# A change to a kernel

A Trainium2 kernel in raw Bass. Each change is traced through the code before it is run; then its result is given, and at the end why.

## The inputs

From the reference program:

~~~python
kernel_name = 'mk_dlrm_tower_d1_rec_r8_8e6c21'
~~~

The reference program's inputs, by name, type and shape:

~~~text
r_dense_features: float32 [2048, 128]
ids: int32 [2048, 26]
tbl_0: float32 [12500, 128]
tbl_1: float32 [1250, 128]
tbl_2: float32 [12500, 128]
tbl_3: float32 [125000, 128]
tbl_4: float32 [12500, 128]
tbl_5: float32 [12500, 128]
tbl_6: float32 [1000, 128]
tbl_7: float32 [1250, 128]
tbl_8: float32 [1250, 128]
tbl_9: float32 [1000, 128]
tbl_10: float32 [1250, 128]
tbl_11: float32 [12500, 128]
tbl_12: float32 [1250, 128]
tbl_13: float32 [12500, 128]
tbl_14: float32 [12500, 128]
tbl_15: float32 [1000, 128]
tbl_16: float32 [1000, 128]
tbl_17: float32 [1000, 128]
tbl_18: float32 [1000, 128]
tbl_19: float32 [12500, 128]
tbl_20: float32 [1000, 128]
tbl_21: float32 [1250, 128]
tbl_22: float32 [1000, 128]
tbl_23: float32 [1250, 128]
tbl_24: float32 [1250, 128]
tbl_25: float32 [1000, 128]
W_top1: float32 [607, 512]
b_top1: float32 [512]
W_top2: float32 [512, 256]
b_top2: float32 [256]
W_top3: float32 [256, 1]
~~~

## The kernel

This version passes the check below. Parts that the changes do not touch are left out, as marked.

~~~python
from collections import namedtuple
from contextlib import ExitStack
import concourse.bass as bass
from concourse import mybir
F32 = mybir.dt.float32
F32R = mybir.dt.float32r
I32 = mybir.dt.int32
ALU = mybir.AluOpType
ACT = mybir.ActivationFunctionType
P = 128
LOOKED_UP = (6, 9, 15, 16, 17, 18, 20, 22, 25)
GATHERED = tuple(f for f in range(26) if f not in LOOKED_UP)
FEATURES = 1 + len(GATHERED) + len(LOOKED_UP)
ROWS = 1 + len(GATHERED)
LOOKUPS = len(LOOKED_UP)
PAIRS = FEATURES * (FEATURES - 1) // 2
LATER = FEATURES - 1
BANK = 512
TILES = 4
CHUNK_COUNT = 4
HALF = TILES // 2
CHUNK = TILES * P
GROUP = 4
GROUPS = P // GROUP
TALL = GROUP * FEATURES
QUAD = 32
ACROSS = (GROUP - 1) * QUAD + QUAD - 4
TURN = BANK // P
TURNS = -(-ROWS // TURN)
UNIT = 8
UNITS = GROUPS // UNIT
COLS_TURNS = -(-LATER // TURN)
K_PAIRS = 3
PK = PAIRS // K_PAIRS
K1 = 1 + K_PAIRS
K_ROWS = 8
HOTS = LOOKUPS * K_ROWS
H1_SLOTS = 2
HOT_SLOTS = 4
ID_SLOTS = 2
ID_BANKS = 1
FIRST_TILES = (0, 1, TILES)
RING_ROWS = 44
RING_TILES = 3
FETCHED = {9: 17, 12: 17, 15: 17}
FETCH_STEP = 8
FETCHES = len(FETCHED) * P // FETCH_STEP
FETCHES_A_CHUNK = 12
LATE = 6
LATE_BLOCKS = {("columns", 6): 4, ("pairs", 2): 4, **{("layer1", n): 4 for n in range(4)}}
BLOCKS = {("unit", 0, 1): 2, ("unit", 0, 2): 3, ("unit", 0, 3): 3, **{("unit", 1, u): 4 for u in range(UNITS)},
          **{("unit", t, u): 3 for t in (2, 3) for u in range(UNITS)}, **LATE_BLOCKS}
assert sum(BLOCKS.values()) == HOTS and sum(n for step, n in BLOCKS.items() if step[0] == "unit") == LATE * K_ROWS
STEPS = ([("unit", t, u) for t in range(TILES) for u in range(UNITS)] + [("columns", g) for g in range(COLS_TURNS)]
         + [("pairs", k) for k in range(K_PAIRS)] + [("layer1", n) for n in range(4)])
LAYER2_AFTER = ((), (0,), (), (1, 2))
FIRST_TURNS = {(5, 3): (0,), (5, 7): (1,), (7, 1): (2,), (7, 5): (3,), (8, 1): (4,)}
DMA = 16
SPREAD = 112
Part = namedtuple("Part", "n first tiles at")
CHUNKS = [Part(n, n * TILES, TILES, 0) for n in range(CHUNK_COUNT)]
LAST, CLOSING = CHUNKS[-1], CHUNKS[-2]
EARLY = Part(LAST.n, LAST.first, HALF, 0)
FINAL = Part(LAST.n + 1, LAST.first + HALF, HALF, HALF)
PARTS = len(CHUNKS) + 1
def width(part):
    return part.tiles * P
def groups_in(part):
    return part.tiles * GROUPS
def samples_of(part):
    return slice(part.at * P, (part.at + part.tiles) * P)
def offset(row):
    return row * FEATURES - row * (row + 1) // 2
def turn_range(g):
    return g * TURN, min((g + 1) * TURN, ROWS)
def gathers_until(tile, g):
    f0, f1 = turn_range(g)
    return sum(1 for t in range(tile % RING_TILES, tile + 1, RING_TILES) for f in range(max(f0, 1), f1) if FETCHED.get(t) != f)
def turns_before(u):
    return range(-(-u * TURNS // UNITS), min(-(-(u + 1) * TURNS // UNITS), TURNS))
def turns_until(row):
    return row // ROWS * TURNS + row % ROWS // TURN + 1
def blocks_before(step):
    return sum(BLOCKS.get(before, 0) for before in STEPS[:STEPS.index(step)])
def blocks_after(*step):
    return range(blocks_before(step), blocks_before(step) + BLOCKS.get(step, 0))
def hots_after(*step):
    blocks = blocks_after(*step)
    first = 0 if step == ("unit", 0, 0) else min(blocks.start + HOT_SLOTS, HOTS)
    return range(first, min(blocks.stop + HOT_SLOTS, HOTS))
def dlrm_tower(nc, dense, ids, ids_t, tables, w1, b1, w2, b2, w3, out):
    B, D = dense.shape
    H1, H2 = w1.shape[1], w2.shape[1]
    N1, N2 = H1 // P, H2 // P
    tiles = CHUNK_COUNT * TILES
    RK = tables[LOOKED_UP[0]].shape[0] // K_ROWS
# ... lines 97 to 99 left out
    COLS_STEPS = (-(-COLS_TURNS // 2), COLS_TURNS // 2)
    with ExitStack() as ctx:
        def sb(name, shape, dt=F32):
            return ctx.enter_context(nc.sbuf_tensor(name, shape, dt))
        def sem(name):
            return ctx.enter_context(nc.semaphore(name))
        ident = sb("ident", [P, P])
        w1_hi = sb("w1_hi", [P, K1, H1], F32R)
        w1_lo = sb("w1_lo", [P, K1, H1], F32R)
        w2_hi = sb("w2_hi", [P, N1, H2], F32R)
        w2_lo = sb("w2_lo", [P, N1, H2], F32R)
        w3_sb = sb("w3_sb", [P, N2])
        b1_sb = sb("b1_sb", [P, N1])
        b2_sb = sb("b2_sb", [P, N2])
# ... lines 114 to 123 left out
        looked_up = sb("looked_up", [P, LOOKUPS, CHUNK])
        input_hi = sb("input_hi", [P, K1, CHUNK], F32R)
        input_lo = sb("input_lo", [P, K1, CHUNK], F32R)
        y = sb("y", [P, LAST.first])
        gram = sb("gram", [P, TILES * GROUPS, LATER])
        h1_hi = sb("h1_hi", [P, H1_SLOTS, CHUNK], F32R)
        h1_lo = sb("h1_lo", [P, H1_SLOTS, CHUNK], F32R)
        pairs_room = turned[:, (TILES - 1) % 2].rearrange("p i f -> p (i f)")[:, 0:GROUP * PAIRS]
        raw = [room[0:RK, n * K_ROWS * D:(n + 1) * K_ROWS * D]
               for room in (looked_up[:, 0:LOOKUPS - 2].rearrange("p s b -> p (s b)"), turned[:].rearrange("p a i f -> p (a i f)"))
               for n in range(room.shape[1] // (K_ROWS * D))][0:LOOKUPS]
        late_room = gram[:].rearrange("p a f -> p (a f)")
        h2 = late_room[:, TILES * GROUPS * LATER - N2 * CHUNK:TILES * GROUPS * LATER].rearrange("p (n b) -> p n b", n=N2)
        half_room = HALF * GROUPS * LATER
        early_pairs_room = late_room[:, half_room:half_room + GROUP * PAIRS]
        half_h2 = late_room[:, half_room:half_room + N2 * HALF * P].rearrange("p (n b) -> p n b", n=N2)
        last_y = late_room[0:1, half_room + N2 * HALF * P:half_room + N2 * HALF * P + CHUNK]
        w1_raw = late_room[:, 0:K1 * H1].rearrange("p (k n) -> p k n", k=K1)
        w2_raw = late_room[:, K1 * H1:K1 * H1 + N1 * H2]
        fetched_ids = late_room[ACROSS:ACROSS + 1, 0:len(FETCHED) * P].bitcast(I32).rearrange("p (i r) -> p i r", r=P)
        w1_again = looked_up[:, LOOKUPS - 3, :]
        y_rows = table_ids[0:LAST.first, 0, 0:P].bitcast(F32)
        id_rows = table_ids[0:26, 0, 0:CHUNK]
        id_values = table_ids[0:26, 1, 0:CHUNK].bitcast(F32)
        turn_bank = [ctx.enter_context(nc.psum_tensor(f"turn_bank{i}", [P, TURN, P], F32)) for i in range(2)]
        gram_bank = [ctx.enter_context(nc.psum_tensor(f"gram_bank{i}", [P, BANK], F32)) for i in range(2)]
        spare_bank = ctx.enter_context(nc.psum_tensor("spare_bank", [P, BANK], F32))
        row_number = ctx.enter_context(nc.psum_tensor("row_number", [P, BANK], F32))
        late_bank = [ctx.enter_context(nc.psum_tensor(f"late_bank{i}", [P, BANK], F32)) for i in range(2)]
# ... lines 153 to 187 left out
        pairs_turned = sem("pairs_turned")
        pairs_hi_made = sem("pairs_hi_made")
        pairs_split = sem("pairs_split")
        dense_hi_made = sem("dense_hi_made")
        dense_split = sem("dense_split")
        h1_summed = sem("h1_summed")
        h1_made = sem("h1_made")
        h1_hi_made = sem("h1_hi_made")
        h1_split = sem("h1_split")
        h1_used = sem("h1_used")
        h2_summed = sem("h2_summed")
        h2_made = sem("h2_made")
        y_summed = sem("y_summed")
        y_copied = sem("y_copied")
        y_turned = sem("y_turned")
        y_rows_copied = sem("y_rows_copied")
        stored = sem("stored")
        w1_rows = w1[first_pair:first_pair + PAIRS, :].rearrange("(k p) n -> p k n", p=PK)
        weight_loads = [
            (w1_raw[:, 0, :], w1[0:D, :]),
            (w1_raw[0:PK, 1:K1, :], w1_rows),
            (w1_again, w1[dense_again:dense_again + D, :]),
            (w2_raw.rearrange("p (k n) -> p k n", k=N1), w2.rearrange("(k p) n -> p k n", p=P)),
            (w3_sb[:], w3),
            (b1_sb[:], b1),
            (b2_sb[:], b2),
        ]
# ... lines 215 to 217 left out
        whole_turn_bank = [turn_bank[i][:].rearrange("p f b -> p (f b)") for i in range(2)]
        whole_cols_bank = [*whole_turn_bank, *free_bank, whole_turn_bank[0], free_bank[0]]
        early_cols_bank = [spare_bank[:], row_number[:], late_bank[1][:], *free_bank[0:2], spare_bank[:], row_number[:]]
        final_cols_bank = [spare_bank[:], row_number[:], whole_turn_bank[0], *free_bank[0:2], spare_bank[:], row_number[:]]
        whole_pairs_bank = free_bank
        half_pairs_bank = [bank[:, 0:HALF * P] for bank in (gram_bank[1], spare_bank, row_number)]
        shared_h1_bank = [late_bank[n % 2][:] for n in range(N1)]
        final_h1_bank = [late_bank[0][:], late_bank[1][:], whole_turn_bank[1], free_bank[0]]
        whole_h2_bank = [free_bank[2], free_bank[0]]
        closing_h2_bank = [free_bank[2], row_number[:]]
        half_h2_bank = [spare_bank[:], row_number[:]]
        y_bank = late_bank[0][:, 0:TILES]
        y_rows_bank = late_bank[1][0:LAST.first, 0:P]
        last_y_bank = whole_turn_bank[0][0:1]
        assert len(whole_cols_bank) == len(early_cols_bank) == len(final_cols_bank) == COLS_TURNS and len(half_h2_bank) == N2 and len(LAYER2_AFTER) == N1
        def pairs_of(part):
            room = early_pairs_room if part is EARLY else pairs_room
            return room[0:groups_in(part)].rearrange("p (q f) -> p q f", q=GROUP)
        def cols_bank(part, g):
            if part.tiles == TILES:
                return whole_cols_bank[g][0:groups_in(part)]
            return (early_cols_bank if part is EARLY else final_cols_bank)[g][0:groups_in(part)]
        def h1_bank(part, n):
            return (final_h1_bank if part is FINAL else shared_h1_bank)[n][:, 0:width(part)]
        def h1_slot(h1, part, n):
            if part.tiles == TILES:
                return h1[:, n % H1_SLOTS, :]
            return h1[:, n // 2, n % 2 * width(part):(n % 2 + 1) * width(part)]
        def dense_parts_ahead(part):
            return 3 if part is FINAL else 2
        def pairs_bank(part, k):
            return (whole_pairs_bank if part.tiles == TILES else half_pairs_bank)[k][0:PK]
        def h2_bank(part, n):
            if part is CLOSING:
                return closing_h2_bank[n]
            return (whole_h2_bank if part.tiles == TILES else half_h2_bank)[n][:, 0:width(part)]
        def h2_of(part, n):
            return h2[:, n] if part.tiles == TILES else half_h2[:, n]
        def h2_order(part):
            return range(N2 - 1, -1, -1) if part.tiles == TILES else range(N2)
        def copy_products(engine, chunk, n):
            mine = int(engine is nc.scalar)
            copy = nc.scalar.copy if mine else nc.vector.tensor_copy
            if chunk.n == 0 and n < 2:
                engine.wait_ge(w2_lo_made, 1)
                engine.wait_ge(w1_lo_made, K1)
            engine.wait_ge(gram_done, chunk.first * UNITS + n + 1)
            of = gram_bank[mine][0:ACROSS, 0:UNIT * LATER].rearrange("p (k f) -> p k f", k=UNIT)
            room = n % (HALF * UNITS) if chunk is LAST else n
            copy(gram[0:ACROSS, room * UNIT:(room + 1) * UNIT, :], of).then_inc(gram_copied[mine], 1)
        def copy_cols(engine, part, g):
            copy = nc.scalar.copy if g % 2 else nc.vector.tensor_copy
            if g < 2:
                engine.wait_ge(dense_split, TILES + part.first + part.tiles)
            engine.wait_ge(cols_turned, part.n * COLS_TURNS + g + 1)
            for i in range(g * TURN, min((g + 1) * TURN, LATER)):
                of = cols_bank(part, g)[:, i % TURN * P:(i % TURN + 1) * P].rearrange("p (q f) -> p q f", q=GROUP)
                last = copy(pairs_of(part)[:, :, offset(i):offset(i + 1)], of[:, :, i + 1:FEATURES])
            last.then_inc(cols_copied[g % 2], 1)
        def copy_rows(engine, chunk, t, turns):
            copy = nc.scalar.copy if engine is nc.scalar else nc.vector.tensor_copy
            for g in turns:
                n = t * TURNS + g
                engine.wait_ge(dense_split, TILES + chunk.first + t - 1)
                engine.wait_ge(rows_turned, chunk.first * TURNS + n + 1)
                f0, f1 = turn_range(g)
                to = turned[:, t % 2].rearrange("p i (q f) -> p f q i", q=GROUP)
                of = turn_bank[n % 2][:, 0:f1 - f0, :].rearrange("p f (q i) -> p f q i", q=GROUP)
                copy(to[:, f0:f1], of).then_inc(rows_copied[n % 2], 1)
        def place_found(engine, chunk, t):
            copy = nc.scalar.copy if engine is nc.scalar else nc.vector.tensor_copy
            placed = first_placed if t == 0 else found_placed
            engine.wait_ge(found_copied, (chunk.n + 2) * LOOKUPS)
            if t >= 2:
                engine.wait_ge(gram_done, (chunk.first + t - 1) * UNITS)
            to = turned[:, t % 2].rearrange("p i (q f) -> p f q i", q=GROUP)[:, ROWS:FEATURES]
            of = looked_up[:, :, t * P:(t + 1) * P].rearrange("p s (q i) -> p s q i", q=GROUP)
            copy(to, of).then_inc(placed, 1)
        def wait_all_rows(engine, turns):
            for i in range(2):
                if (turns + 1 - i) // 2 > 0:
                    engine.wait_ge(rows_copied[i], (turns + 1 - i) // 2)
        def id_bank(s):
            return spare_bank[0:RK, 0:CHUNK]
        def id_slot(s):
            return looked_up[0:RK, LOOKUPS - 2 + (s + 1) % 2, 0:CHUNK]
        def found_bank(chunk, s):
            if chunk.n == 0:
                bank = late_bank[s % 2]
            elif s > LATE:
                bank = gram_bank[1]
            elif s == LATE:
                bank = whole_turn_bank[(s + 1) % 2]
            else:
                bank = (spare_bank, *late_bank)[s % 3]
            return bank[:, 0:width(chunk)]
        def found_before(chunk, s):
            if chunk.n == 0 or s == LATE:
                return s - 2
            return s - (3 if s < LATE else 1)
        def height(k):
            return P if k == 0 else PK
        block = ctx.enter_context(nc.Block())
        @block.sync
        def _(sp):
            def load_dense(n):
                if n >= tiles:
                    return
                if n * ROWS >= RING_ROWS:
                    sp.wait_ge(rows_turned, turns_until(n * ROWS - RING_ROWS))
                sp.dma_start(rows[:, n * ROWS % RING_ROWS, :], dense_tiles[n]).then_inc(dense_loaded[n % RING_TILES], DMA)
            def load_ids(chunk, s):
                lookup = chunk.n * LOOKUPS + s
                sp.wait_ge(one_hot_made, max(lookup - ID_SLOTS + 1, LOOKUPS) * K_ROWS)
                sp.dma_start(table_ids[:, lookup % ID_SLOTS, 0:width(chunk)],
                             ids_t[LOOKED_UP[s], chunk.first * P:(chunk.first + chunk.tiles) * P].partition_broadcast(P)
                             ).then_inc(ids_loaded[s], DMA)
            def load_table(s):
                of = tables[LOOKED_UP[s]].rearrange("(p k) d -> p (k d)", k=K_ROWS)
                sp.dma_start(raw[s][0:SPREAD], of[0:SPREAD]).then_inc(table_loaded[s], DMA)
                sp.dma_start(raw[s][SPREAD:RK], of[SPREAD:RK]).then_inc(table_rest_loaded[s], DMA)
            def store_rows():
                sp.wait_ge(y_rows_copied, 1)
                sp.dma_start(out[0:LAST.first * P, :].rearrange("(n p) o -> n (p o)", p=P), y_rows).then_inc(stored, DMA)
            def store_half(part):
                sp.wait_ge(y_copied, part.n + 2)
                sp.dma_start(out[part.first * P:(part.first + part.tiles) * P, :].rearrange("b n -> n b"),
                             last_y[:, samples_of(part)]).then_inc(stored, DMA)
            def load_index(i):
                first, end = [*FIRST_TILES, tiles][i:i + 2]
                sp.dma_start(index[:, first:end, :], index_tiles[:, first:end, :]).then_inc(index_loaded[i], DMA)
            def load_fetched_ids():
                sp.wait_ge(w2_lo_made, 1)
                sp.wait_ge(w1_lo_made, K1)
                for i, (tile, f) in enumerate(FETCHED.items()):
                    sp.dma_start(fetched_ids[:, i], ids_t[GATHERED[f - 1]:GATHERED[f - 1] + 1, tile * P:(tile + 1) * P]
                                 ).then_inc(fetched_ids_loaded, DMA)
            def fetch_rows(steps):
                for n in steps:
                    i, first = divmod(n * FETCH_STEP, P)
                    table = tables[GATHERED[list(FETCHED.values())[i] - 1]]
                    if n == 0:
                        sp.wait_ge(fetched_ids_loaded, len(FETCHED) * DMA)
                    _, numbers = nc.values_load_multi_w_load_instructions(
                        fetched_ids[0:1, i, first:first + FETCH_STEP], engines=(mybir.EngineType.SP,), min_val=0,
                        max_val=table.shape[0] - 1, skip_runtime_bounds_check_because="they are row numbers of the table")
                    for r, number in enumerate(numbers, first):
                        sp.dma_start(fetched[r:r + 1, i, :], table[bass.ds(number, 1), :]).then_inc(rows_fetched[i], DMA)
            load_index(0)
            sp.dma_start(id_rows, ids_t[:, 0:CHUNK]).then_inc(id_rows_loaded, DMA)
            load_table(0)
            load_dense(0)
# ... lines 370 to 374 left out
            for to, of in weight_loads:
                sp.dma_start(to, of).then_inc(weights_loaded, DMA)
            load_index(2)
            load_dense(2)
# ... lines 379 to 410 left out
            store_half(FINAL)
            sp.wait_ge(stored, 3 * DMA)
        @block.gpsimd
        def _(pool):
# ... lines 415 to 419 left out
            for t in range(tiles):
                if t in FIRST_TILES:
                    pool.wait_ge(index_loaded[FIRST_TILES.index(t)], DMA)
                for n, f in enumerate(GATHERED):
                    if FETCHED.get(t) == n + 1:
# ... lines 425 to 428 left out
                    pool.indirect_dma_start(
                        out=rows[:, row % RING_ROWS, :], out_offset=None, in_=tables[f],
                        in_offset=bass.IndirectOffsetOnAxis(ap=index[:, t, f:f + 1], axis=0),
                    ).then_inc(gathered[t % RING_TILES][(n + 1) // TURN], DMA)
        @block.tensor
        def _(pe):
            def look_up(chunk, blocks):
                for n in blocks:
# ... lines 437 to 441 left out
                    if k == 0 and s == 1:
                        pe.wait_ge(y_copied, max(chunk.n, 1))
                    pe.wait_ge(one_hot_made, chunk.n * HOTS + n + 1)
                    hot = one_hot[:, n % HOT_SLOTS, 0:width(chunk)]
                    bank = found_bank(chunk, s)
                    pe.matmul(bank, table_hi[:, s, k, :], hot, start=k == 0, stop=False)
                    pe.matmul(bank, table_lo[:, s, k, :], hot, start=False, stop=k == K_ROWS - 1).then_inc(one_hot_used, 1)
            def turn_rows(chunk, t, turns):
                tile = chunk.first + t
                i, times = tile % RING_TILES, tile // RING_TILES + 1
                for g in turns:
                    n = t * TURNS + g
                    f0, f1 = turn_range(g)
                    if g == 0:
                        pe.wait_ge(dense_loaded[i], times * DMA)
                    if n < 2 and chunk.n > 0:
                        pe.wait_ge(found_copied, (chunk.n + 1) * LOOKUPS + LATE + n)
                    pe.wait_ge(gathered[i][g], DMA * gathers_until(tile, g))
                    if f0 <= FETCHED.get(tile, -1) < f1:
                        pe.wait_ge(rows_fetched[list(FETCHED).index(tile)], P * DMA)
                    if chunk.first * TURNS + n >= 2:
                        pe.wait_ge(rows_copied[n % 2], (chunk.first * TURNS + n) // 2)
                    for f in range(f0, f1):
# ... lines 465 to 467 left out
                        last = pe.transpose(turn_bank[n % 2][:, f - f0, :], of, ident[:])
                    last.then_inc(rows_turned, 1)
            def products(chunk, t, u):
                if u == 0:
# ... lines 472 to 478 left out
                for k in range(UNIT):
                    for q in range(GROUP):
                        sample = turned[:, t % 2, u * UNIT + k, q * FEATURES:(q + 1) * FEATURES]
                        last = pe.matmul(gram_bank[n % 2][q * QUAD:q * QUAD + FEATURES, k * LATER:(k + 1) * LATER],
                                         sample, sample[:, 0:LATER], start=True, stop=True)
                last.then_inc(gram_done, 1)
            def turn_products(part, g):
                if g == 0:
                    for i in range(2):
                        pe.wait_ge(gram_copied[i], UNITS + (part.first + part.tiles) * UNITS // 2)
                if part.tiles == TILES:
                    if g == 2 and part is not LAST:
                        pe.wait_ge(found_copied, (part.n + 2) * LOOKUPS + LATE - 2)
                    if g >= COLS_TURNS - 2:
                        pe.wait_ge(cols_copied[0], part.n * COLS_STEPS[0] + g - (COLS_TURNS - 2) + 1)
                else:
                    if g == 0:
                        pe.wait_ge(y_rows_copied, 1)
                    if g == 2 and part is FINAL:
                        pe.wait_ge(y_copied, EARLY.n + 2)
                    if g >= COLS_TURNS - 2:
                        pe.wait_ge(cols_copied[g - (COLS_TURNS - 2)], part.n * COLS_STEPS[g - (COLS_TURNS - 2)] + 1)
                for i in range(g * TURN, min((g + 1) * TURN, LATER)):
                    last = pe.transpose(cols_bank(part, g)[:, i % TURN * P:i % TURN * P + ACROSS],
                                        gram[0:ACROSS, 0:groups_in(part), i], ident[0:ACROSS, 0:ACROSS])
                last.then_inc(cols_turned, 1)
            def turn_pairs(part, k):
                high = groups_in(part)
                if k == 0:
                    for i in range(2):
                        pe.wait_ge(cols_copied[i], (part.n + 1) * COLS_STEPS[i])
                to = pairs_bank(part, k).rearrange("p (t q i) -> p q t i", q=GROUP, i=GROUPS)
                for q in range(GROUP):
                    last = pe.transpose(to[:, q], pairs_of(part)[:, q, k * PK:(k + 1) * PK], ident[0:high, 0:high])
                last.then_inc(pairs_turned, 1)
            def add_layer1(part, n, k):
                p, cols = height(k), slice(n * P, (n + 1) * P)
                for w, x in ((w1_hi, input_hi), (w1_hi, input_lo), (w1_lo, input_hi)):
                    last = pe.matmul(h1_bank(part, n), w[0:p, k, cols], x[0:p, k, samples_of(part)],
                                     start=k == 0 and x is input_hi and w is w1_hi, stop=k == K1 - 1 and w is w1_lo)
                return last
            def dense_ahead(part, n):
                if n == 0:
                    if part.n == 0:
                        pe.wait_ge(weights_loaded, len(weight_loads) * DMA)
                        pe.wait_ge(w1_lo_made, K1)
                        pe.wait_ge(w2_lo_made, 1)
                    pe.wait_ge(dense_split, TILES + part.first + part.tiles)
                    if part is not FINAL:
                        pe.wait_ge(y_copied, part.n + 1)
                if part.tiles == TILES:
                    pe.wait_ge(found_copied, (part.n + 2) * LOOKUPS + LATE - 1 + n)
                elif part is EARLY and n == 1:
                    pe.wait_ge(cols_copied[0], part.n * COLS_STEPS[0] + 2)
                elif part is FINAL and n < 2:
                    pe.wait_ge(h1_split, EARLY.n * N1 + n + 3)
                add_layer1(part, n, 0)
            def layer1(part, n):
                if n >= 2 and part is not FINAL:
                    pe.wait_ge(h1_split, part.n * N1 + n - 1)
                for k in range(int(n < dense_parts_ahead(part)), K1):
                    if n == 0:
                        pe.wait_ge(pairs_split, part.n * K_PAIRS + k)
                    last = add_layer1(part, n, k)
                last.then_inc(h1_summed, 1)
            def layer2(part, k):
                pe.wait_ge(h1_split, part.n * N1 + k + 1)
                for n in h2_order(part):
                    for w, x in ((w2_hi, h1_hi), (w2_hi, h1_lo), (w2_lo, h1_hi)):
                        last = pe.matmul(h2_bank(part, n), w[:, k, n * P:(n + 1) * P], h1_slot(x, part, k),
                                         start=k == 0 and x is h1_hi and w is w2_hi, stop=k == N1 - 1 and w is w2_lo)
                    if k == N1 - 1:
                        last.then_inc(h2_summed, 1)
                    elif n == h2_order(part)[-1]:
                        last.then_inc(h1_used, 1)
            def layer3(part):
                pe.wait_ge(h2_made, (part.n + 2) * N2)
                for t in range(part.tiles):
                    for k in range(N2):
                        last = pe.matmul(y_bank[:, t:t + 1], h2_of(part, k)[:, t * P:(t + 1) * P], w3_sb[:, k:k + 1],
                                         start=k == 0, stop=k == N2 - 1)
                last.then_inc(y_summed, 1)
            def half_layer3(part):
                if part is EARLY:
                    wait_all_rows(pe, tiles * TURNS)
                for k in range(N2):
                    pe.wait_ge(h2_made, (part.n + 1) * N2 + k + 1)
                    last = pe.matmul(last_y_bank[:, 0:width(part)], w3_sb[:, k:k + 1], h2_of(part, k), start=k == 0, stop=k == N2 - 1)
                last.then_inc(y_summed, 1)
            def turn_outputs():
                pe.wait_ge(y_copied, LAST.n + 1)
                pe.transpose(y_rows_bank, y[:], ident[:]).then_inc(y_turned, 1)
            def first_products(chunk):
                turn_rows(chunk, 1, turns_before(0))
                if chunk.n > 0:
                    pe.wait_ge(h2_made, (chunk.n + 1) * N2)
                products(chunk, 0, 0)
                if chunk.n > 0:
                    layer3(CHUNKS[chunk.n - 1])
            def work_off(chunk, following):
                first_products(chunk)
                for t in range(TILES):
                    for u in range(int(t == 0), UNITS):
                        if t + 1 < TILES:
                            turn_rows(chunk, t + 1, turns_before(u))
                        products(chunk, t, u)
                        look_up(following, blocks_after("unit", t, u))
                dense_ahead(chunk, 0)
                for g in range(COLS_TURNS):
                    turn_products(chunk, g)
                    if g == COLS_TURNS - 1:
                        pe.wait_ge(cols_copied[1], chunk.n * COLS_STEPS[1] + 1)
                    look_up(following, blocks_after("columns", g))
                for k in range(K_PAIRS):
                    turn_pairs(chunk, k)
                    look_up(following, blocks_after("pairs", k))
                dense_ahead(chunk, 1)
                if chunk is CLOSING:
                    return
                for n in range(N1):
                    layer1(chunk, n)
                    blocks = blocks_after("layer1", n)
                    if n < N1 - 1:
                        look_up(following, blocks)
                    turn_rows(following, 0, (n,))
                    for k in LAYER2_AFTER[n]:
                        layer2(chunk, k)
                turn_rows(following, 0, range(N1, TURNS))
                look_up(following, blocks)
                layer2(chunk, N1 - 1)
            def work_off_last():
# ... lines 610 to 651 left out
                dense_ahead(EARLY, 1)
                pe.wait_ge(pairs_split, EARLY.n * K_PAIRS + 1)
                products(LAST, 2, 1)
                layer1(EARLY, 0)
# ... lines 656 to 668 left out
                turn_rows(LAST, 3, (4,))
                layer2(EARLY, 3)
                products(LAST, 3, 0)
                dense_ahead(FINAL, 2)
                products(LAST, 3, 1)
                half_layer3(EARLY)
                products(LAST, 3, 2)
                products(LAST, 3, 3)
                for g in range(COLS_TURNS):
                    turn_products(FINAL, g)
                for k in range(K_PAIRS):
                    turn_pairs(FINAL, k)
                for n in range(N1):
                    layer1(FINAL, n)
                    for k in LAYER2_AFTER[n]:
                        layer2(FINAL, k)
                layer2(FINAL, N1 - 1)
                half_layer3(FINAL)
            def spread_ids(s):
                if s == 0:
                    pe.wait_ge(ident_made, 2)
                    pe.wait_ge(id_values_made, 1)
                if s >= ID_BANKS:
                    pe.wait_ge(ids_copied, s - ID_BANKS + 1)
                f = LOOKED_UP[s]
                pe.matmul(id_bank(s), ident[0:26, f:f + 1].broadcast_to([26, RK]), id_values,
                          start=True, stop=True).then_inc(ids_spread, 1)
            spread_ids(0)
            spread_ids(1)
# ... lines 698 to 710 left out
        def _(act):
            def copy_found(chunk, blocks):
                for n in blocks:
                    s = n // K_ROWS
                    if n == K_ROWS - 1 and chunk.n > 0:
                        act.wait_ge(first_placed, chunk.n)
                        act.wait_ge(found_placed, chunk.first - chunk.n)
                    if n % K_ROWS == K_ROWS - 1:
                        act.wait_ge(one_hot_used, (chunk.n + 1) * HOTS + n + 1)
                        bank = found_bank(chunk, s)
                        nc.scalar.copy(looked_up[:, s, 0:width(chunk)], bank).then_inc(found_copied, 1)
            def copy_pairs(part, k):
                act.wait_ge(pairs_turned, part.n * K_PAIRS + k + 1)
                nc.scalar.copy(input_hi[0:PK, 1 + k, samples_of(part)], pairs_bank(part, k)).then_inc(pairs_hi_made, 1)
            def relu1(part, n):
                if n >= H1_SLOTS and part.tiles == TILES:
                    act.wait_ge(h1_used, part.n * (N1 - 1) + n - H1_SLOTS + 1)
                act.wait_ge(h1_summed, part.n * N1 + n + 1)
                for to, made in ((h1_slot(h1_hi, part, n), h1_hi_made), (h1_bank(part, n), h1_made)):
                    nc.scalar.activation(to, h1_bank(part, n), ACT.Relu, bias=b1_sb[:, n:n + 1]).then_inc(made, 1)
            def relu2(part, i):
                n = h2_order(part)[i]
                act.wait_ge(h2_summed, part.n * N2 + i + 1)
                nc.scalar.activation(h2_of(part, n), h2_bank(part, n), ACT.Relu, bias=b2_sb[:, n:n + 1]).then_inc(h2_made, 1)
            def copy_output_rows():
                act.wait_ge(one_hot_made, len(CHUNKS) * HOTS)
                act.wait_ge(y_turned, 1)
                nc.scalar.copy(y_rows, y_rows_bank).then_inc(y_rows_copied, 1)
            def copy_output(part):
                act.wait_ge(y_summed, part.n + 1)
                if part.tiles < TILES:
                    nc.scalar.copy(last_y[:, samples_of(part)], last_y_bank[:, 0:width(part)]).then_inc(y_copied, 1)
                else:
                    nc.scalar.copy(y[:, part.first:part.first + part.tiles], y_bank[:, 0:part.tiles]).then_inc(y_copied, 1)
            def work_off(chunk, following):
                for t in range(TILES):
                    for u in range(UNITS):
                        if u == 0 and t == TILES - 2:
                            place_found(act, chunk, TILES - 1)
                            copy_found(following, range(blocks_before(("unit", t, 0))))
                        if t + 1 < TILES:
                            copy_rows(act, chunk, t + 1, turns_before(u))
                        if u % 2:
                            copy_products(act, chunk, t * UNITS + u)
                        if t == 0 and u == 0 and chunk.n > 0:
                            copy_output(CHUNKS[chunk.n - 1])
                        if u == 1 and t < TILES - 2:
                            place_found(act, chunk, t + 1)
                        if t >= TILES - 2:
                            copy_found(following, blocks_after("unit", t, u))
                for g in range(COLS_TURNS):
                    if g % 2:
                        copy_cols(act, chunk, g)
                    copy_found(following, blocks_after("columns", g))
                for k in range(K_PAIRS):
                    copy_pairs(chunk, k)
                    copy_found(following, blocks_after("pairs", k))
                if chunk is CLOSING:
                    return
                for n in range(N1):
                    relu1(chunk, n)
                    if n < N1 - 1:
                        copy_found(following, blocks_after("layer1", n))
                    copy_rows(act, following, 0, (n,) if n % 2 == 0 else ())
                copy_rows(act, following, 0, (4,))
                copy_found(following, blocks_after("layer1", N1 - 1))
                for i in range(N2):
                    relu2(chunk, i)
            def work_off_last():
# ... lines 780 to 812 left out
                copy_products(act, LAST, 2 * UNITS + 3)
                relu1(EARLY, N1 - 1)
                copy_rows(act, LAST, 3, (4,))
                for i in range(N2):
                    relu2(EARLY, i)
                copy_products(act, LAST, 3 * UNITS + 1)
                copy_output(EARLY)
                copy_products(act, LAST, 3 * UNITS + 3)
                for g in range(1, COLS_TURNS, 2):
                    copy_cols(act, FINAL, g)
                for k in range(K_PAIRS):
                    copy_pairs(FINAL, k)
                for n in range(N1):
                    relu1(FINAL, n)
                for n in range(N2):
                    relu2(FINAL, n)
                copy_output(FINAL)
            act.sem_inc(found_copied, LOOKUPS)
            act.sem_inc(gram_copied[1], UNITS)
            act.sem_inc(h2_made, N2)
            act.sem_inc(y_copied, 1)
            def round_table(s):
                act.wait_ge(table_loaded[s], DMA)
                act.wait_ge(table_rest_loaded[s], DMA)
                if s > 0:
                    act.wait_ge(lo_made, s)
                for half in range(2):
                    nc.scalar.copy(gram_bank[half][0:RK, :].bitcast(F32R), raw[s][:, half * BANK:(half + 1) * BANK]).then_inc(hi_shown, 1)
                nc.scalar.copy(table_hi[:, s].rearrange("p k d -> p (k d)"), raw[s]).then_inc(hi_made, 1)
            def copy_ids(s):
                if s >= 2:
                    act.wait_ge(one_hot_made, (s - 1) * K_ROWS)
                act.wait_ge(ids_spread, s + 1)
                nc.scalar.copy(id_slot(s), id_bank(s)).then_inc(ids_copied, 1)
            round_table(0)
            copy_ids(0)
# ... lines 849 to 851 left out
            for s in range(2, LOOKUPS):
# ... lines 853 to 861 left out
                if s + 1 < LOOKUPS:
                    round_table(s + 1)
            nc.scalar.copy(w2_hi[:].rearrange("p k n -> p (k n)"), w2_raw).then_inc(w2_hi_made, 1)
            for k in range(K1):
                nc.scalar.copy(w1_hi[0:height(k), k], w1_raw[0:height(k), k]).then_inc(w1_hi_made, 1)
            copy_found(CHUNKS[0], range((LOOKUPS - 2) * K_ROWS, (LOOKUPS - 1) * K_ROWS))
            copy_rows(act, CHUNKS[0], 0, (4,))
# ... lines 869 to 874 left out
        def _(dve):
            def one_hots(chunk, blocks):
                wide = width(chunk)
                for n in blocks:
                    s, k = divmod(n, K_ROWS)
                    if k == 0:
                        if chunk.n == 0:
                            dve.wait_ge(ids_copied, s + 1)
                        else:
                            dve.wait_ge(ids_loaded[s], chunk.n * DMA)
                    dve.wait_ge(one_hot_used, (chunk.n + 1) * HOTS + n - HOT_SLOTS + 1)
                    hot = one_hot[:, n % HOT_SLOTS, 0:wide]
                    if chunk.n == 0:
                        last = nc.vector.tensor_scalar(hot, id_slot(s), row_number_sb[:, k:k + 1], None, ALU.is_equal)
                    else:
                        last = nc.vector.tensor_tensor(hot, table_ids[0:RK, (chunk.n * LOOKUPS + s) % ID_SLOTS, 0:wide],
                                                       row_number[0:RK, k:k + 1].broadcast_to([RK, wide]), ALU.is_equal)
                    last.then_inc(one_hot_made, 1)
            def copy(to, of):
                return nc.vector.tensor_tensor(to, of, of, ALU.max)
            def split_dense(chunk, t):
                samples = slice(t * P, (t + 1) * P)
                dense_t = turned[:, t % 2].rearrange("p i (q f) -> p f q i", q=GROUP)[:, 0]
                hi, lo = (part[:, 0, samples].rearrange("p (q i) -> p q i", q=GROUP) for part in (input_hi, input_lo))
                copy(hi, dense_t).then_inc(dense_hi_made, 1)
                dve.wait_ge(dense_hi_made, chunk.first + t + 1)
                nc.vector.tensor_tensor(lo, dense_t, hi.bitcast(F32), ALU.subtract).then_inc(dense_split, 1)
            def split_pairs(part, k):
                of, samples = pairs_bank(part, k), samples_of(part)
                dve.wait_ge(pairs_hi_made, part.n * K_PAIRS + k + 1)
                nc.vector.tensor_tensor(input_lo[0:PK, 1 + k, samples], of, input_hi[0:PK, 1 + k, samples].bitcast(F32),
                                        ALU.subtract).then_inc(pairs_split, 1)
            def split_h1(part, n):
                dve.wait_ge(h1_hi_made, part.n * N1 + n + 1)
                dve.wait_ge(h1_made, part.n * N1 + n + 1)
                nc.vector.tensor_tensor(h1_slot(h1_lo, part, n), h1_bank(part, n),
                                        h1_slot(h1_hi, part, n).bitcast(F32), ALU.subtract).then_inc(h1_split, 1)
            def work_off(chunk, following):
                for t in range(TILES):
                    for u in range(UNITS):
                        if u % 2 == 0:
                            copy_products(dve, chunk, t * UNITS + u)
                        if u + 1 == UNITS:
                            split_dense(chunk, t)
                        one_hots(following, hots_after("unit", t, u))
                for g in range(COLS_TURNS):
                    if g % 2 == 0:
                        copy_cols(dve, chunk, g)
                    one_hots(following, hots_after("columns", g))
                for k in range(K_PAIRS):
                    split_pairs(chunk, k)
                    one_hots(following, hots_after("pairs", k))
                if chunk is CLOSING:
                    return
                for n in range(N1):
                    one_hots(following, hots_after("layer1", n))
                    split_h1(chunk, n)
                    copy_rows(dve, following, 0, (n,) if n % 2 else ())
                place_found(dve, following, 0)
            def wait_dense_turned(t):
                n = t * TURNS
                dve.wait_ge(rows_copied[n % 2], (LAST.first * TURNS + n) // 2 + 1)
            def work_off_last():
# ... lines 938 to 951 left out
                split_h1(CLOSING, 3)
                dve.wait_ge(h1_summed, (CLOSING.n + 1) * N1)
                split_dense(LAST, 0)
                copy_rows(dve, LAST, 2, (1,))
# ... lines 956 to 973 left out
                split_dense(LAST, 3)
                split_h1(EARLY, 2)
                split_h1(EARLY, 3)
                copy_rows(dve, LAST, 3, (3,))
                copy_products(dve, LAST, 3 * UNITS)
                copy_products(dve, LAST, 3 * UNITS + 2)
                for g in range(0, COLS_TURNS, 2):
                    copy_cols(dve, FINAL, g)
                for k in range(K_PAIRS):
                    split_pairs(FINAL, k)
                for n in range(N1):
                    split_h1(FINAL, n)
            dve.sem_inc(gram_copied[0], UNITS)
            dve.sem_inc(one_hot_used, HOTS)
            dve.sem_inc(dense_split, TILES)
            dve.wait_ge(id_rows_loaded, DMA)
            nc.vector.tensor_copy(id_values, id_rows).then_inc(id_values_made, 1)
            dve.wait_ge(numbers_made, 1)
            nc.vector.tensor_copy(row_number[0:RK, 0:K_ROWS], row_number_int[:]).then_inc(numbers_ready, 1)
            nc.vector.tensor_copy(row_number_sb[:], row_number_int[:]).then_inc(numbers_ready, 1)
            dve.wait_ge(numbers_ready, 2)
            one_hots(CHUNKS[0], range(HOT_SLOTS))
            for s in range(LOOKUPS):
                low = table_lo[:, s].rearrange("p k d -> p (k d)")
                for half in range(2):
                    cols = slice(half * BANK, (half + 1) * BANK)
                    dve.wait_ge(hi_shown, 2 * s + half + 1)
                    last = nc.vector.tensor_tensor(low[:, cols], raw[s][:, cols], gram_bank[half][0:RK, :], ALU.subtract)
                last.then_inc(lo_made, 1)
                one_hots(CHUNKS[0], range(max(HOT_SLOTS, s * K_ROWS), (s + 1) * K_ROWS))
                if s == LOOKUPS - 2:
                    dve.wait_ge(weights_loaded, len(weight_loads) * DMA)
                    nc.vector.tensor_tensor(w1_raw[:, 0], w1_raw[:, 0], w1_again, ALU.add).then_inc(w1_merged, 1)
            dve.wait_ge(w2_hi_made, 1)
            nc.vector.tensor_tensor(w2_lo[:].rearrange("p k n -> p (k n)"), w2_raw,
                                    w2_hi[:].rearrange("p k n -> p (k n)").bitcast(F32), ALU.subtract).then_inc(w2_lo_made, 1)
            for k in range(K1):
                if k == 1:
# ... lines 1012 to 1014 left out
                nc.vector.tensor_tensor(w1_lo[0:height(k), k], w1_raw[0:height(k), k],
                                        w1_hi[0:height(k), k].bitcast(F32), ALU.subtract).then_inc(w1_lo_made, 1)
            for chunk in CHUNKS[:-1]:
                work_off(chunk, CHUNKS[chunk.n + 1])
            work_off_last()
_TABLES = [f"tbl_{i}" for i in range(26)]
_INS = ["r_dense_features", "ids", *_TABLES, "W_top1", "b_top1", "W_top2", "b_top2", "W_top3"]
_BY_PARTITION = ("b_top1", "b_top2", "W_top3")
def _rows_by_slot(d):
    at = {}
    for a in range(FEATURES):
        for b in range(a + 1, FEATURES):
            at[a, b] = d + len(at)
    table = [0] + [1 + f for f in GATHERED + LOOKED_UP]
    order = [at[tuple(sorted((table[a], table[b])))] for a in range(FEATURES) for b in range(a + 1, FEATURES)]
    return list(range(d)) + order + list(range(d + PAIRS, d + PAIRS + d))
def kernel(**inputs):
# ... lines 1032 to 1042 left out
    for name, a in given.items():
        a = _np.ascontiguousarray(a)
        arrays[f"in_{name}_dram"] = a
        args[name] = nc.dram_tensor(f"in_{name}_dram", a.shape, _mybir.dt.from_np(a.dtype), kind="ExternalInput").ap()
    shape = (given["r_dense_features"].shape[0], 1)
    out = nc.dram_tensor("out_0_dram", shape, F32, kind="ExternalOutput").ap()
# ... lines 1049 to 1053 left out
~~~

## The check

Each version is built for the chip and then run in the instruction-level simulator with its race detector on. The run must end, and the outputs must be finite and agree with the reference within bounds. A version can fail by a data race, a semaphore race, a deadlock, NaN or inf, wrong values, a read of memory that it has not written, or a refusal by the build. The simulator fills memory that was never written with NaN and refuses most reads of bytes that still belong to an earlier tile.

## Change 1, to the kernel above

~~~diff
--- before.py
+++ after.py
@@ -54,6 +54,7 @@
 STEPS = ([("unit", t, u) for t in range(TILES) for u in range(UNITS)] + [("columns", g) for g in range(COLS_TURNS)]
          + [("pairs", k) for k in range(K_PAIRS)] + [("layer1", n) for n in range(4)])
 LAYER2_AFTER = ((), (0,), (), (1, 2))
+FINAL_LAYER2_AFTER = ((), (), (0,), (1, 2))
 FIRST_TURNS = {(5, 3): (0,), (5, 7): (1,), (7, 1): (2,), (7, 5): (3,), (8, 1): (4,)}
 DMA = 16
 SPREAD = 112
@@ -137,7 +138,8 @@
         half_room = HALF * GROUPS * LATER
         early_pairs_room = late_room[:, half_room:half_room + GROUP * PAIRS]
         half_h2 = late_room[:, half_room:half_room + N2 * HALF * P].rearrange("p (n b) -> p n b", n=N2)
-        last_y = late_room[0:1, half_room + N2 * HALF * P:half_room + N2 * HALF * P + CHUNK]
+        y_quarters = late_room[:, half_room + N2 * HALF * P:half_room + N2 * HALF * P + TILES * QUAD]
+        final_relu = looked_up[:, 0:N1, 0:HALF * P]
         w1_raw = late_room[:, 0:K1 * H1].rearrange("p (k n) -> p k n", k=K1)
         w2_raw = late_room[:, K1 * H1:K1 * H1 + N1 * H2]
         fetched_ids = late_room[ACROSS:ACROSS + 1, 0:len(FETCHED) * P].bitcast(I32).rearrange("p (i r) -> p i r", r=P)
@@ -228,8 +230,10 @@
         half_h2_bank = [spare_bank[:], row_number[:]]
         y_bank = late_bank[0][:, 0:TILES]
         y_rows_bank = late_bank[1][0:LAST.first, 0:P]
-        last_y_bank = whole_turn_bank[0][0:1]
+        last_y_bank = whole_turn_bank[0][:, 0:HALF * QUAD]
         assert len(whole_cols_bank) == len(early_cols_bank) == len(final_cols_bank) == COLS_TURNS and len(half_h2_bank) == N2 and len(LAYER2_AFTER) == N1
+        def y_of(part):
+            return slice(part.at * QUAD, (part.at + part.tiles) * QUAD)
         def pairs_of(part):
             room = early_pairs_room if part is EARLY else pairs_room
             return room[0:groups_in(part)].rearrange("p (q f) -> p q f", q=GROUP)
@@ -341,8 +345,8 @@
                 sp.dma_start(out[0:LAST.first * P, :].rearrange("(n p) o -> n (p o)", p=P), y_rows).then_inc(stored, DMA)
             def store_half(part):
                 sp.wait_ge(y_copied, part.n + 2)
-                sp.dma_start(out[part.first * P:(part.first + part.tiles) * P, :].rearrange("b n -> n b"),
-                             last_y[:, samples_of(part)]).then_inc(stored, DMA)
+                sp.dma_start(out[part.first * P:(part.first + part.tiles) * P, :].rearrange("(g b) n -> g (b n)", g=GROUP),
+                             y_quarters[0:P:QUAD, y_of(part)]).then_inc(stored, DMA)
             def load_index(i):
                 first, end = [*FIRST_TILES, tiles][i:i + 2]
                 sp.dma_start(index[:, first:end, :], index_tiles[:, first:end, :]).then_inc(index_loaded[i], DMA)
@@ -551,6 +555,18 @@
                         last.then_inc(h2_summed, 1)
                     elif n == h2_order(part)[-1]:
                         last.then_inc(h1_used, 1)
+            def final_layer2(k):
+                pe.wait_ge(h1_hi_made, FINAL.n * N1 + k + 1)
+                for n in range(N2):
+                    for w in (w2_hi, w2_lo):
+                        pe.matmul(h2_bank(FINAL, n), w[:, k, n * P:(n + 1) * P], h1_slot(h1_hi, FINAL, k),
+                                  start=k == 0 and w is w2_hi, stop=False)
+                pe.wait_ge(h1_split, FINAL.n * N1 + k + 1)
+                for n in range(N2):
+                    last = pe.matmul(h2_bank(FINAL, n), w2_hi[:, k, n * P:(n + 1) * P], h1_slot(h1_lo, FINAL, k),
+                                     start=False, stop=k == N1 - 1)
+                    if k == N1 - 1:
+                        last.then_inc(h2_summed, 1)
             def layer3(part):
                 pe.wait_ge(h2_made, (part.n + 2) * N2)
                 for t in range(part.tiles):
@@ -563,7 +579,10 @@
                     wait_all_rows(pe, tiles * TURNS)
                 for k in range(N2):
                     pe.wait_ge(h2_made, (part.n + 1) * N2 + k + 1)
-                    last = pe.matmul(last_y_bank[:, 0:width(part)], w3_sb[:, k:k + 1], h2_of(part, k), start=k == 0, stop=k == N2 - 1)
+                    for g in range(GROUP):
+                        samples = slice(g * HALF * QUAD, (g + 1) * HALF * QUAD)
+                        last = pe.matmul(last_y_bank[g * QUAD:g * QUAD + 1], w3_sb[:, k:k + 1], h2_of(part, k)[:, samples],
+                                         start=k == 0, stop=k == N2 - 1)
                 last.then_inc(y_summed, 1)
             def turn_outputs():
                 pe.wait_ge(y_copied, LAST.n + 1)
@@ -680,9 +699,9 @@
                     turn_pairs(FINAL, k)
                 for n in range(N1):
                     layer1(FINAL, n)
-                    for k in LAYER2_AFTER[n]:
-                        layer2(FINAL, k)
-                layer2(FINAL, N1 - 1)
+                    for k in FINAL_LAYER2_AFTER[n]:
+                        final_layer2(k)
+                final_layer2(N1 - 1)
                 half_layer3(FINAL)
             def spread_ids(s):
                 if s == 0:
@@ -728,6 +747,9 @@
                 act.wait_ge(h1_summed, part.n * N1 + n + 1)
                 for to, made in ((h1_slot(h1_hi, part, n), h1_hi_made), (h1_bank(part, n), h1_made)):
                     nc.scalar.activation(to, h1_bank(part, n), ACT.Relu, bias=b1_sb[:, n:n + 1]).then_inc(made, 1)
+            def final_relu1(n):
+                act.wait_ge(h1_summed, FINAL.n * N1 + n + 1)
+                nc.scalar.activation(h1_slot(h1_hi, FINAL, n), h1_bank(FINAL, n), ACT.Relu, bias=b1_sb[:, n:n + 1]).then_inc(h1_hi_made, 1)
             def relu2(part, i):
                 n = h2_order(part)[i]
                 act.wait_ge(h2_summed, part.n * N2 + i + 1)
@@ -739,7 +761,8 @@
             def copy_output(part):
                 act.wait_ge(y_summed, part.n + 1)
                 if part.tiles < TILES:
-                    nc.scalar.copy(last_y[:, samples_of(part)], last_y_bank[:, 0:width(part)]).then_inc(y_copied, 1)
+                    high = (GROUP - 1) * QUAD + 1
+                    nc.scalar.copy(y_quarters[0:high, y_of(part)], last_y_bank[0:high]).then_inc(y_copied, 1)
                 else:
                     nc.scalar.copy(y[:, part.first:part.first + part.tiles], y_bank[:, 0:part.tiles]).then_inc(y_copied, 1)
             def work_off(chunk, following):
@@ -823,7 +846,7 @@
                 for k in range(K_PAIRS):
                     copy_pairs(FINAL, k)
                 for n in range(N1):
-                    relu1(FINAL, n)
+                    final_relu1(n)
                 for n in range(N2):
                     relu2(FINAL, n)
                 copy_output(FINAL)
@@ -909,6 +932,13 @@
                 dve.wait_ge(h1_made, part.n * N1 + n + 1)
                 nc.vector.tensor_tensor(h1_slot(h1_lo, part, n), h1_bank(part, n),
                                         h1_slot(h1_hi, part, n).bitcast(F32), ALU.subtract).then_inc(h1_split, 1)
+            def split_final_h1(n):
+                dve.wait_ge(h1_summed, FINAL.n * N1 + n + 1)
+                nc.vector.tensor_scalar(final_relu[:, n], h1_bank(FINAL, n), b1_sb[:, n:n + 1], 0.0, ALU.add, ALU.max).then_inc(h1_made, 1)
+                dve.wait_ge(h1_hi_made, FINAL.n * N1 + n + 1)
+                dve.wait_ge(h1_made, FINAL.n * N1 + n + 1)
+                nc.vector.tensor_tensor(h1_slot(h1_lo, FINAL, n), final_relu[:, n],
+                                        h1_slot(h1_hi, FINAL, n).bitcast(F32), ALU.subtract).then_inc(h1_split, 1)
             def work_off(chunk, following):
                 for t in range(TILES):
                     for u in range(UNITS):
@@ -982,7 +1012,7 @@
                 for k in range(K_PAIRS):
                     split_pairs(FINAL, k)
                 for n in range(N1):
-                    split_h1(FINAL, n)
+                    split_final_h1(n)
             dve.sem_inc(gram_copied[0], UNITS)
             dve.sem_inc(one_hot_used, HOTS)
             dve.sem_inc(dense_split, TILES)
~~~

### Trace

1. Diff in order.
- `FINAL_LAYER2_AFTER` sets the layer 2 order for FINAL.
- `last_y` becomes `y_quarters` in `late_room`, and `final_relu` is a new view of `looked_up`.
- `last_y_bank` widens to 128 partitions and narrows to 64 columns; `y_of` is new.
- `store_half` reads four partitions of `y_quarters`.
- `final_layer2` waits on `h1_hi_made`, then `h1_split`, and drops the `h1_used` increment.
- `half_layer3` runs four matmuls per k, at partitions 0, 32, 64 and 96.
- The PE tail calls `final_layer2`.
- `final_relu1` drops the in-place activation and its `h1_made`.
- `copy_output` copies 97 partitions.
- `split_final_h1` makes the relu on Vector, increments `h1_made`, then subtracts.

2. Room for `y_quarters`. FEATURES = 1+17+9 = 27, LATER = 26, so `late_room` has 128*26 = 3328 columns and `half_room` is 1664. The code implies N1 = 4 and, from the h2 bank lists, N2 = 2. `half_h2` takes 1664..2176, and `y_quarters` takes 2176..2304. EARLY uses 2176..2240 and FINAL uses 2240..2304. Does a gram copy of LAST reach there? `room = n % (HALF * UNITS)` is at most 7, ending at 8*8*26 = 1664. It does not.

3. `early_pairs_room` covers 1664..3068 on partitions 0..63, so `y_quarters` now overlaps more of it than partition 0. Its last readers are PE transposes of EARLY, before `half_layer3(EARLY)` in PE program order. The Trainium skill's TensorE page says matmuls complete in program order, and ACT waits `y_summed`. Its writers reached PE through `cols_copied`. CLOSING's `h2` starts at 3328-1024 = 2304, just beyond. No overlap is unordered.

4. Are the 97 partitions read by `nc.scalar.copy(y_quarters[0:high, ...], last_y_bank[0:high])` all written? Matmuls write rows 0, 32, 64 and 96. The other rows of `turn_bank[0]` hold row transposes, which output 128 feature partitions (the w1 load puts `w1[0:D]` on all of `w1_raw`, so D = 128). Columns 0..63 therefore hold old finite data; only the four useful rows are stored. Both shapes are [97, 64].

5. Accumulation in `half_layer3`. k=0 starts in quadrants 0, 1, 2 and 3, then k=1 adds in each. Could the start at g=1 clear g=0's bits? The zero region is bank × written quadrant, so each group has its own. The output starts are legal column tiles and K is the full 128 rows.

6. Bank reuse. EARLY is preceded by `wait_all_rows(pe, tiles * TURNS)`. FINAL's g=2 transpose into `whole_turn_bank[0]` waits `y_copied` at EARLY.n+2 = 5, so EARLY's copy out is finished. FINAL's layer 3 follows `turn_pairs`, which waited every FINAL column copy. Closed.

7. The store. `out` for 256 samples becomes [4, 64], with sample g*64+b. The matmul takes `h2_of[:, g*64:(g+1)*64]`, the same map. `y_quarters[0:P:QUAD, ...]` selects partitions 0, 32, 64 and 96 through dim 0, with 64 columns each. The later dimension stays in a partition, as DMA needs. `stored` still totals three increments of 16.

8. `final_relu` = slots 0..3, columns 0..255 of `looked_up`. Who may still read there? `place_found` for t=0 and t=1 of LAST. Their products must have used the placed rows before EARLY's h1, and h1 of FINAL is later on PE. The exact waits of `products` are left out (lines 472 to 478), as is much of `work_off_last`; nothing printed contradicts this. LAST t=3 reads columns 384..511, disjoint. Each n has its own slot.

9. `h1_made`. CLOSING and EARLY plus the others give 4 parts * 4 = 16 ACT increments. DVE itself waits 16 in `split_h1(EARLY, 3)`. Its own increments then make 17..20, each waited at 16+n+1. ACT adds none for FINAL, so no other increment can satisfy these waits. The subtract's same-engine read of `final_relu` is covered by that wait.

10. `final_layer2`. Order on PE: layer1(0), layer1(1), layer1(2), k=0, layer1(3), k=1, 2, then k=3. For k=0, PE waits `h1_hi_made` 17, then `h1_split` 17; for k=3 it waits 20 and 20. FINAL's `h1_hi_made` depends only on `h1_summed`, already issued, so no cycle appears. Products are w2_hi*hi, w2_lo*hi and w2_hi*lo, the former three. Start occurs once per bank and stop on the last lo product. `h2_summed` rises twice. The dropped `h1_used` is waited only when `part.tiles == TILES`, before FINAL.

11. Reuse of h1 slots. ACT writes FINAL's `h1_hi` after `h1_summed` 17+n, which follows all `layer2(EARLY, ...)` on PE. DVE writes lo only after the same sums. The h2 banks are spare and row_number; PE has waited `pairs_split` through FINAL's third pair block before using them.

12. New operand legality: `tensor_scalar` has one PSUM tensor, a [P,1] fp32 bias and immediate 0.0, with SBUF output. relu(x+b) agrees with ACT's value apart at most from a rounding, and lo is the residual against the hi actually stored.

13. Can ACT and DVE now read one bank together? For n=0 both wait `h1_summed` 17. ACT runs `activation(h1_slot(h1_hi...), h1_bank(FINAL, 0))`, and DVE runs `tensor_scalar(final_relu[:, 0], h1_bank(FINAL, 0), ...)`. DVE's `h1_hi_made` wait comes after its PSUM read. Nothing orders the two reads. The skill's PSUM page says different-engine reads of one bank × quadrant collide on silicon. Neither writes the bank, so there is no data hazard in the usual sense: the bytes are constant from PE's stop onward. Whether the simulator's detector counts reads against reads cannot be read from the code. The old form ordered these accesses, which gives no evidence either way.

14. After those reads no later instruction writes FINAL's h1 banks: layer 3 uses `turn_bank[0]`, h1 uses `turn_bank[1]` and others. So no write meets either reader.

15. Weighing: counts, extents and accumulation groups close. The riskiest new access is DVE's bank read beside ACT's. The shared `h1_summed` wait orders both behind PE and both only read, which settles values but leaves a possible bank-conflict report. The forecast is a pass, with B as the alternative.

Verdict before the run: it passes the check (chance of passing: 69 in 100).

### Result

The version failed with a data race.

~~~text
PsumBankConflict: PSUM bank conflict (core 0): Activation READ(late_bank0) and the earlier DVE READ(late_bank0) both use PSUM bank 6, partitions 0-31, and nothing orders them: the earlier instruction is DVE instruction #498 and engine Activation is only synchronized with DVE instructions through #497.
Prior Instruction I-9778 : DVE TensorScalarPtr wait:S[h1_summed]>=17 out=[dt.float32@looked_up_set:[[4608, 128], [1, 256]]] in=[dt.float32@late_bank0_set:[[512, 128], [1, 256]], dt.float32@b1_sb_set:[[4, 128], [1, 1]], 0] op0=AluOpType.add reverse0=False op1=AluOpType.max reverse1=False apply_transpose=False is_tensor_scalar_addr=False is_scalar_tensor_tensor=False is_tensor_tensor_scan=False negate_second_output=False  update:S[h1_made]++1
Current Instruction I-8755 : ACT Activation wait:S[h1_summed]>=17 out=[dt.float32r@h1_hi_set:[[1024, 128], [1, 256]]] in=[dt.float32@late_bank0_set:[[512, 128], [1, 256]], dt.float32@b1_sb_set:[[4, 128], [1, 1]], 1, 0] func=ActivationFunctionType.Relu  update:S[h1_hi_made]++1
~~~

## Trying a fix

Step 13 found it: ACT's I-8755 and DVE's I-9778 both wait only for h1_summed 17 and read late_bank0, bank 6, unordered. All four n share the slip. Waiting for h1_hi_made before DVE's read orders them, and lets PE's hi products start first.

~~~diff
--- before.py
+++ after.py
@@ -934,7 +934,6 @@
                                         h1_slot(h1_hi, part, n).bitcast(F32), ALU.subtract).then_inc(h1_split, 1)
             def split_final_h1(n):
-                dve.wait_ge(h1_summed, FINAL.n * N1 + n + 1)
+                dve.wait_ge(h1_hi_made, FINAL.n * N1 + n + 1)
                 nc.vector.tensor_scalar(final_relu[:, n], h1_bank(FINAL, n), b1_sb[:, n:n + 1], 0.0, ALU.add, ALU.max).then_inc(h1_made, 1)
-                dve.wait_ge(h1_hi_made, FINAL.n * N1 + n + 1)
                 dve.wait_ge(h1_made, FINAL.n * N1 + n + 1)
                 nc.vector.tensor_tensor(h1_slot(h1_lo, FINAL, n), final_relu[:, n],
~~~

Each `tensor_scalar` now follows ACT's read of the same bank, and through it PE's sum, so dropping DVE's `h1_summed` wait loses no order. ACT and PE's hi products never wait on DVE's matching step before `h1_hi_made`, so no cycle forms; all counts stay. What remains is a fault hidden in the tail, such as `final_relu` slots 1 to 3 or FINAL's four-quadrant output. Their printed orders close, so a pass is likely. Chance of passing: 88 in 100.

The patched version passed the check.

The run confirms that `h1_hi_made` before DVE's bank read cures the conflict; it was not run on a chip. It gives up the overlap of DVE's relu with Activation's on one bank; the separate relu into `final_relu` stays. The forecast's "Their printed orders close" goes too far: the `place_found` calls for LAST, which read the `looked_up` bytes that `final_relu` takes over, are in left-out lines. With the patch, a call that Activation makes before its FINAL relu is ordered by `h1_hi_made`, but where the calls stand is not printed. No other printed place needs mending.

## Why change 1 failed

The Trainium skill's PSUM page gives the rule: two engines on one bank and quadrant at once collide, reads against reads included. Before the change, `split_h1` waited for `h1_hi_made` and `h1_made`, both incremented by Activation, before it touched the bank. On a chip, where the reads overlap, the page reports error 1004 and mostly wrong data for the readers.

The trace in hindsight. The forecast of a pass was wrong. Step 13 found the exact pair and wrote "Nothing orders the two reads", then excused it: "Neither writes the bank, so there is no data hazard in the usual sense". It assumed that unchanged bytes make the reads safe, and step 15 repeated this as "which settles values". The PSUM page that step 13 itself cites says that colliding readers mostly get wrong data, so a fixed bank content settles nothing. Step 13 also left open whether the detector counts reads against reads, although a collision that the page describes was reason enough to forecast a failure.

Step 4 is incomplete: for FINAL, `turn_bank[0]` was also overwritten on partitions 0 to 63 by the g = 2 column transposes. The bytes are finite either way.

To carry over. When two of the Tensor, Vector and Scalar engines access the same PSUM bank and quadrant and nothing orders the two accesses, treat it as a bank conflict, even if neither writes. Look for a chain of waits, direct or through another engine, that leads from the end of one access to the start of the other.
